# A change to a kernel

A Trainium2 kernel in raw Bass for eight cores. Each change is traced through the code before it is run; then its result is given, and at the end why.

## The inputs

From the reference program:

~~~python
kernel_name = 'mk_seq_postln_d1_jaxref_2048_932df3'
def setup_inputs(seed: int = 0):
    np.random.seed(seed)
    _w = jnp.asarray
    def _L0_attn_setup():
        import jax, jax.numpy as jnp
        import numpy as np
        B, S, D = (2, 2048, 2048)
        H, KVH, DH = (16, 4, 128)
        WIN = 128
        THETA = 10000.0
        def _rotate_half(t):
            half = t.shape[-1] // 2
            return jnp.concatenate([-t[..., half:], t[..., :half]], axis=-1)
        def _rope_tables(seq_len, head_dim, theta, dtype):
            inv_freq = 1.0 / theta ** (jnp.arange(0, head_dim, 2, dtype=jnp.float32) / head_dim)
            freqs = jnp.arange(seq_len, dtype=jnp.float32)[:, None] * inv_freq[None, :]
            cos = jnp.repeat(jnp.cos(freqs), 2, axis=-1).astype(dtype)
            sin = jnp.repeat(jnp.sin(freqs), 2, axis=-1).astype(dtype)
            return (cos[None, :, None, :], sin[None, :, None, :])
        key = jax.random.key(seed)
        ks = jax.random.split(key, 5)
        return {'x': jax.random.normal(ks[0], (B, S, D), dtype=jnp.float32), 'Wq': jax.random.normal(ks[1], (H * DH, D), dtype=jnp.float32) * 0.02, 'Wk': jax.random.normal(ks[2], (KVH * DH, D), dtype=jnp.float32) * 0.02, 'Wv': jax.random.normal(ks[3], (KVH * DH, D), dtype=jnp.float32) * 0.02, 'Wo': jax.random.normal(ks[4], (D, H * DH), dtype=jnp.float32) * 0.02}
    _L0_attn_in = _L0_attn_setup()
    def _L0_ffn_setup():
        import jax, jax.numpy as jnp
        import numpy as np
        _FP4_LUT = jnp.array([0.0, 0.5, 1.0, 1.5, 2.0, 3.0, 4.0, 6.0, -0.0, -0.5, -1.0, -1.5, -2.0, -3.0, -4.0, -6.0], dtype=jnp.float32)
        GROUP_SIZE = 128
        EPS = 1e-06
        def _dequant_fp4(packed_i32, scales_f16, group_size):
            out_f, in_p = packed_i32.shape
            w = packed_i32.astype(jnp.uint32)
            shifts = jnp.arange(8, dtype=jnp.uint32) * 4
            nib = w[:, :, None] >> shifts & jnp.uint32(15)
            vals = _FP4_LUT[nib.astype(jnp.int32)].reshape(out_f, in_p * 8)
            s = scales_f16.astype(jnp.float32).T
            s_full = jnp.repeat(s, group_size, axis=1)
            return vals * s_full
        key = jax.random.key(seed)
        k1, k2, k3, k4, k5 = jax.random.split(key, 5)
        B, S, H, I = (4, 2048, 2048, 5632)
        x = jax.random.normal(k1, (B, S, H), dtype=jnp.float32)
        gate_up_packed = jax.random.randint(k2, (2 * I, H // 8), 0, 2147483647, dtype=jnp.int32)
        gate_up_scales = jax.random.uniform(k3, (H // GROUP_SIZE, 2 * I), dtype=jnp.float32).astype(jnp.float16)
        down_packed = jax.random.randint(k4, (H, I // 8), 0, 2147483647, dtype=jnp.int32)
        down_scales = jax.random.uniform(k5, (I // GROUP_SIZE, H), dtype=jnp.float32).astype(jnp.float16)
        return {'x': x, 'gate_up_packed': gate_up_packed, 'gate_up_scales': gate_up_scales, 'down_packed': down_packed, 'down_scales': down_scales}
    _L0_ffn_in = _L0_ffn_setup()
    _d = {
        "L0_attn_x": _L0_attn_in["x"],
        "L0_attn_Wq": _L0_attn_in["Wq"],
        "L0_attn_Wk": _L0_attn_in["Wk"],
        "L0_attn_Wv": _L0_attn_in["Wv"],
        "L0_attn_Wo": _L0_attn_in["Wo"],
        "L0_ffn_gate_up_packed": _L0_ffn_in["gate_up_packed"],
        "L0_ffn_gate_up_scales": _L0_ffn_in["gate_up_scales"],
        "L0_ffn_down_packed": _L0_ffn_in["down_packed"],
        "L0_ffn_down_scales": _L0_ffn_in["down_scales"],
    }
    _x0 = _d["L0_attn_x"]
    _d["L0_attn_x"] = jax.random.normal(jax.random.fold_in(jax.random.key(seed), 1), (4, 4096, 2048), dtype=_x0.dtype)
    del _x0
    return _d
~~~

## The kernel

This version passes the check below. Parts that the changes do not touch are left out, as marked.

~~~python
import numpy as np
import ml_dtypes
import concourse.bass as bass
import concourse.mybir as mybir
from concourse.bass_utils import run_bass_kernel_spmd
F32 = mybir.dt.float32
BF16 = mybir.dt.bfloat16
F16 = mybir.dt.float16
U16 = mybir.dt.uint16
AF = mybir.ActivationFunctionType
ALU = mybir.AluOpType
AX = mybir.AxisListType
BF = ml_dtypes.bfloat16
S = 4096
D = 2048
NH, KVH, DH = 16, 4, 128
II = 5632
NT = 16
SCALE = float(DH ** -0.5)
UP14 = float(2.0 ** 14)
NEG = -1e30
ORD = [13, 15, 14, 12, 11, 10, 9, 8, 7, 6, 5, 4, 3, 2, 1, 0]
NBLK = [min(2 * i + 3, 32) for i in range(NT)]
pi_d = np.array([4 * (p % 512) + p // 512 for p in range(D)])
pi_j = np.array([4 * (p % 1408) + p // 1408 for p in range(II)])
JOBS = []
for _kind, _sp in [("KV", 0), ("KV", 1), ("Q", 0), ("Q", 1)] + [
        (_k, _s) for _s in range(2, 8) for _k in ("KV", "Q")]:
    if _kind == "Q":
        JOBS += [("Q", _sp, _x) for _x in range(8)]
    elif _sp == 0:
        JOBS += [("K", 0, _x) for _x in range(4)] + [("V", 0, _x) for _x in range(4)]
    else:
        for _x in range(4):
            JOBS += [("K", _sp, _x), ("V", _sp, _x)]
NJ = len(JOBS)
ROPE_RANK = []
# ... lines 38 to 41 left out
NROPE = _n
JOB_END = {}
for _n, _j in enumerate(JOBS):
    JOB_END[(_j[0], _j[1])] = _n + 1
ROPES_BY = {k: ROPE_RANK[e - 1] + 1 for k, e in JOB_END.items() if k[0] != "V"}
NU = 4 * NT
NROW = 4 * NU
U_BLK = [NBLK[ORD[u // 4]] for u in range(NU)]
U_CH = [(n + 7) // 8 for n in U_BLK]
U_PAIR = [(n + 1) // 2 for n in U_BLK]
CH0 = [0]
for _r in range(NROW):
    CH0.append(CH0[-1] + U_CH[_r // 4])
PAIR0 = [0]
for _u in range(NU):
    PAIR0.append(PAIR0[-1] + U_PAIR[_u])
NPAIR = PAIR0[-1]
PAIR_UNIT = [u for u in range(NU) for _ in range(U_PAIR[u])]
def on_dve(g):
    return g % 4 == 3
DVE_EV, ACT_EV = [0], [0]
for _g in range(NPAIR):
    DVE_EV.append(DVE_EV[-1] + on_dve(_g))
    ACT_EV.append(ACT_EV[-1] + (not on_dve(_g)))
def pieces(n):
    if n <= 17:
        return [(0, 128 * n)]
    return [(0, 2048), (2048, 128 * n)]
NWJ = 32
W_SLOT = [152 + p * 105 // (4 * NWJ) for p in range(4 * NWJ)]
PLAN = []
for _s in range(NROW + 9):
    q = [("Q", c) for c in range(U_CH[_s // 4])] if _s < NROW else []
    p = []
    if _s >= 5:
        u, quarter = divmod(_s - 5, 4)
        if u < NU:
            a = U_PAIR[u] * quarter // 4
            b = U_PAIR[u] * (quarter + 1) // 4
            p = [("T", PAIR0[u] + x) for x in range(a, b)]
    m = sorted([((i + 0.45) / len(q), e) for i, e in enumerate(q)]
               + [((i + 0.5) / len(p), e) for i, e in enumerate(p)]
               + [((i + 0.6) / W_SLOT.count(_s), ("W", W_SLOT.index(_s) + i))
                  for i in range(W_SLOT.count(_s))], key=lambda z: z[0])
    row = []
    for _, e in m:
        row.append(e)
        if e[0] == "T" and e[1] >= 2:
            row.append(("A", e[1] - 2))
    if _s == NROW + 8:
        row += [("A", NPAIR - 2), ("A", NPAIR - 1)]
    PLAN.append(row)
NSEQ = 264
LAST = 259
def build_program():
    nc = bass.Bass("TRN2", target_bir_lowering=False)
    def inp(name, shape, dt):
        return nc.dram_tensor(name, shape, dt, kind="ExternalInput").ap()
# ... lines 100 to 111 left out
    out_t = nc.dram_tensor("out_t", [NT, 128, D], F32, kind="ExternalOutput").ap()
    qd = nc.dram_tensor("qd", [8, 128, NH, 2, 128], BF16, kind="Internal").ap()
    rd = nc.dram_tensor("rd", [NU, 128, 4], F32, kind="Internal").ap()
    ond = nc.dram_tensor("ond", [NT, 128, NH, 128], BF16, kind="Internal").ap()
    r1d = nc.dram_tensor("r1d", [8, 128, D], F32, kind="Internal").ap()
    x2d = nc.dram_tensor("x2d", [NT, 128, D], F32, kind="Internal").ap()
    x2Td = nc.dram_tensor("x2Td", [8, 128, 16, 128], BF16, kind="Internal").ap()
    yd = nc.dram_tensor("yd", [8, 128, D], F32, kind="Internal").ap()
    def sb(name, kb, shape, dt):
        return nc.alloc_sbuf_tensor_at(name, shape, dt, offset=16512 + int(kb * 1024))
    Ks = [sb(f"K{s}", 4 * s, [128, 4, 512], BF16) for s in range(8)]
    Vs = [sb(f"V{s}", 32 + 4 * s, [128, 4, 512], BF16) for s in range(8)]
    wk = sb("wk", 64, [128, 16, 512], BF16)
    wv = sb("wv", 80, [128, 16, 512], BF16)
    wq = sb("wq", 96, [128, 16, 16, 128], BF16)
    xs = [sb(f"xs{b}", 160 + 16 * b, [128, 16, 512], BF16) for b in range(2)]
    tab = [sb(f"tab{b}", 192 + 4 * b, [128, 2, 512], F32) for b in range(2)]
    t1 = sb("t1", 200, [128, 512], F32)
    qtmp = [sb(f"qtmp{b}", 202 + b, [128, 512], BF16) for b in range(2)]
    Qst = [sb(f"Qst{b}", 204 + b, [128, 2, 2, 128], BF16) for b in range(2)]
    Sbig = [sb(f"Sbig{b}", 64 + 16 * b, [128, 4096], F32) for b in range(2)]
    Pbig = [sb(f"Pbig{b}", 96 + 8 * b, [128, 4096], BF16) for b in range(8)]
    Ssml = [sb(f"Ssml{b}", 64 + 8.5 * b, [128, 2176], F32) for b in range(2)]
    Psml = [sb(f"Psml{b}", 81 + 4.25 * b, [128, 2176], BF16) for b in range(8)]
    Qt = [sb(f"Qt{b}", 160 + 4 * b, [128, NH, 128], BF16) for b in range(2)]
    mask = [sb(f"mask{b}", 168 + 0.5 * b, [128, 2, 128], BF16) for b in range(2)]
    PTs = [sb(f"PTs{b}", 176 + 2 * b, [128, 512], F32) for b in range(4)]
    Ost = [sb(f"Ost{b}", 184 + 4 * b, [128, NH, 128], BF16) for b in range(2)]
    Rsb = [sb(f"Rsb{b}", 192 + 2 * b, [128, 128, 4], F32) for b in range(2)]
    WO_KB = [116 + 4 * x for x in range(11)] + [20, 24, 28] + [52, 56]
    wo = [sb(f"wo{h}", WO_KB[h], [128, D], BF16) for h in range(NH)]
    On = [sb(f"On{b}", kb, [128, NH, 128], BF16) for b, kb in enumerate((196, 200))]
    Oraw = [sb(f"Oraw{b}", 170 + 2 * b, [128, 512], F32) for b in range(2)]
    xw = [sb(f"xw{b}", 60 + 2 * b, [128, 512], F32) for b in range(2)]
    rL1 = sb("rL1", 96, [128, D], F32)
    stg = [sb(f"stg{b}", kb, [128, 512], F32) for b, kb in enumerate((174, 204))]
    xres = [sb(f"xres{b}", 8 * b, [128, D], F32) for b in range(2)]
    r1 = [sb(f"r1{b}", 160 + 8 * b, [128, D], F32) for b in range(2)]
# ... lines 150 to 156 left out
    X = [sb(f"X{b}", 40 + 2 * b, [128, 1024], U16) for b in range(4)]
# ... lines 158 to 163 left out
    x2f = [sb(f"x2f{b}", X2F_KB[b], [128, D], F32) for b in range(8)]
    yb = sb("yb", 204, [128, 8, 4, 6], F32)
    zb = sb("zb", 204.75, [128, 2, 4, 6], F32)
    junk = sb("junk", 205, [128, 512], BF16)
    ident = sb("ident", 206, [128, 128], BF16)
    pswap = sb("pswap", 206.25, [128, 128], BF16)
    identf = sb("identf", 169, [128, 128], F32)
    mm = sb("mm", 206.5, [128, 4, 4], F32)
    mneg = sb("mneg", 206.5625, [128, 4], F32)
    lp = sb("lp", 206.625, [128, 2, 4, 2], F32)
    lsum = sb("lsum", 206.6875, [128, 2, 4], F32)
    rr = sb("rr", 206.75, [128, 2, 4], F32)
    sb1 = sb("sb1", 206.8125, [128, 2, 4, 6], F32)
    mv = sb("mv", 207.0, [128, 2, 2], F32)
    ve = sb("ve", 207.0625, [128, 2], F32)
    vi = sb("vi", 207.09375, [128, 2], F32)
    rstd = sb("rstd", 207.125, [128, 2], F32)
    ymv = sb("ymv", 207.1875, [128, 8, 2], F32)
    ysq = sb("ysq", 207.25, [128, 8], F32)
# ... lines 183 to 194 left out
    sem = nc.alloc_semaphore
    dCon, dWv = sem("dCon"), sem("dWv")
    dX0 = [sem(f"dX0_{c}") for c in range(4)]
    dWk = [sem(f"dWk{c}") for c in range(4)]
    dWq = [sem(f"dWq{c}") for c in range(4)]
    dX = [sem("dXa"), sem("dXb")]
    dTab = [sem("dTabA"), sem("dTabB")]
    dQs = [sem("dQsA"), sem("dQsB")]
    tJ, tSw, aA, vC, vR = sem("tJ"), sem("tSw"), sem("aA"), sem("vC"), sem("vR")
    dQt = [sem("dQtA"), sem("dQtB")]
    dMk = [sem("dMkA"), sem("dMkB")]
    dIf = sem("dIf")
    dRw = [sem("dRwA"), sem("dRwB")]
    dRr = [sem("dRrA"), sem("dRrB")]
    dOs = [sem("dOsA"), sem("dOsB")]
    tQK, tT, tAV = sem("tQK"), sem("tT"), sem("tAV")
    vS, vM, vL, vRc, vEv = sem("vS"), sem("vM"), sem("vL"), sem("vRc"), sem("vEv")
    aE, aEv = sem("aE"), sem("aEv")
    dWo = [sem(f"dWo{h}") for h in range(NH)]
    dOr = [sem(f"dOr{b}") for b in range(2)]
    dXw = [sem("dXwA"), sem("dXwB")]
    dWs = [sem("dWsA"), sem("dWsB")]
# ... lines 217 to 240 left out
    vZ, vZb, vZm, vZe, vZi = sem("vZ"), sem("vZb"), sem("vZm"), sem("vZe"), sem("vZi")
    aYr, aZr, aZb, aN = sem("aYr"), sem("aZr"), sem("aZb"), sem("aN")
    def bf(ap):
        return ap.bitcast(BF16)
    def own_blocks(ap):
        return ap.rearrange("p (t o q) -> p t o q", t=2, o=2)[:, :, 1, :]
    def S_row(s):
        return (Sbig if s < 128 else Ssml)[s % 2]
    def P_row(s):
        return (Pbig if s < 128 else Psml)[s % 8]
    EPI = {140 + 9 * j: j for j in range(8)}
    def y_count(p, dg, tt):
        if p == 1 and dg == 3:
            return 28 + tt + 1
        return 4 * (4 * p + dg) + tt // 2 + 1
    with (
        nc.psum_tensor("ps", [128, 4096], F32) as ps,
        nc.Block() as blk,
    ):
        def bank(b):
            return ps[:, 512 * b:512 * b + 512]
        def sbuf2(k):
            return ps[:, 1024 * (k % 2):1024 * (k % 2) + 1024]
        def x2_row(x):
            return r1[1] if x % 2 else (r1[0], rL1)[x // 2 % 2]
        def xt_bank(x):
            y, m = divmod(x, 2)
            return 4 * (y % 2) + 2 * m if x < 14 else 4 + 2 * m
        def pt(g):
            return bank(4 + g % 2)
        def pair_rows(g):
            u = PAIR_UNIT[g]
            return 64 * min(2, U_BLK[u] - 2 * (g - PAIR0[u]))
        @blk.tensor
        def _(te):
            te.wait_ge(dCon, 32)
            def swap(j):
                q = ROPE_RANK[j]
                te.wait_ge(aA, j + 1)
                if q >= 2:
                    te.wait_ge(vR, q - 1)
                te.matmul(bank(4 + q % 2), pswap[:], qtmp[q % 2][:],
                          start=True, stop=True).then_inc(tSw, 1)
            for j, (kind, sp, x) in enumerate(JOBS):
                out = bank(j % 4)
                if kind == "K" and sp >= 1 and x == 0:
# ... lines 287 to 291 left out
                if j >= 4:
                    if JOBS[j - 4][0] == "V":
                        te.wait_ge(aA, j - 3)
                    else:
                        te.wait_ge(vR, ROPE_RANK[j - 4] + 1)
                if kind == "K":
                    for c in range(16):
# ... lines 299 to 308 left out
                else:
                    for hh in range(2):
                        for c in range(16):
                            ins = te.matmul(out[:, 256 * hh:256 * hh + 256],
                                            wq[:, 2 * x + hh, c, :],
                                            own_blocks(xs[sp % 2][:, c, :]),
                                            start=(c == 0), stop=(c == 15))
                ins.then_inc(tJ, 1)
                if j >= 1 and JOBS[j - 1][0] != "V":
                    swap(j - 1)
            swap(NJ - 1)
            te.wait_ge(aA, NJ)
            te.wait_ge(vR, NROPE)
            for s in range(NROW + 9):
                for kind, e in PLAN[s]:
                    if kind == "Q":
                        u, hh = divmod(s, 4)
                        k, g = divmod(u, 4)
                        n = CH0[s] + e
                        if hh == 0 and g == 0 and e == 0:
                            te.wait_ge(dQt[k % 2], 16 * (k // 2 + 1))
                            te.wait_ge(dMk[k % 2], 16 * (k // 2 + 1))
                        if n >= 2:
                            te.wait_ge(vS, n - 1)
                        b1 = min(8 * e + 8, U_BLK[u])
                        for b0 in range(8 * e, b1, 4):
                            w = 128 * (min(b0 + 4, b1) - b0)
                            c0 = 128 * (b0 - 8 * e)
                            masked = [0] if b0 == 0 else []
                            if b0 <= U_BLK[u] - 1 < b0 + 4 and ORD[k] != 15:
                                masked.append(U_BLK[u] - 1)
                            ins = te.matmul(
                                sbuf2(n)[:, c0:c0 + w], Qt[k % 2][:, 4 * g + hh, :],
                                Ks[b0 // 4][:, g, :w], start=True, stop=not masked)
                            for b in masked:
                                c1 = 128 * (b - 8 * e)
                                ins = te.matmul(
                                    sbuf2(n)[:, c1:c1 + 128], ident[:],
                                    mask[k % 2][:, int(b > 0), :],
                                    start=False, stop=(b == masked[-1]))
                        ins.then_inc(tQK, 1)
                    elif kind == "T":
                        u = PAIR_UNIT[e]
                        if e == PAIR0[u]:
                            te.wait_ge(aE, 4 * u + 4)
                        if e >= 2:
                            if on_dve(e - 2):
                                te.wait_ge(vEv, DVE_EV[e - 1])
                            else:
                                te.wait_ge(aEv, ACT_EV[e - 1])
                        j, n = e - PAIR0[u], pair_rows(e)
                        if e == 0:
                            te.wait_ge(dIf, 16)
                        for hh in range(4):
                            ins = te.transpose(
                                pt(e)[:n, 128 * hh:128 * hh + 128],
                                P_row(4 * u + hh).ap().bitcast(F32)[:, 128 * j:128 * j + n],
                                identf[:])
                        ins.then_inc(tT, 1)
                    elif kind == "W":
                        job, part = divmod(e, 4)
                        k, dg = divmod(job, 4)
                        if part == 0:
                            if dg == 0:
                                te.wait_ge(dOr[k % 2], 16 * (k // 2 + 1))
                            if job >= 1:
                                te.wait_ge(vWe, job)
                        for h in range(4 * part, 4 * part + 4):
                            if job == 0:
                                te.wait_ge(dWo[h], 16)
                            ins = te.matmul(bank(7), On[k % 2][:, h, :],
                                            wo[h][:, 512 * dg:512 * dg + 512],
                                            start=(h == 0), stop=(h == NH - 1))
                        if part == 3:
                            ins.then_inc(tW, 1)
                    else:
                        u = PAIR_UNIT[e]
                        if on_dve(e):
                            te.wait_ge(vEv, DVE_EV[e + 1])
                        else:
                            te.wait_ge(aEv, ACT_EV[e + 1])
                        if e == PAIR0[u] and u >= 1:
                            te.wait_ge(aO, u)
                        j, n = e - PAIR0[u], pair_rows(e)
                        g = u % 4
                        both = bf(PTs[e % 4][:n, :]).rearrange("p (q t) -> p q t", t=2)
                        for t in range(2):
                            ins = te.matmul(bank(6),
                                            Vs[j // 2][:n, 2 * (j % 2) + t,
                                                       128 * g:128 * g + 128],
                                            both[:, :, t], start=(j == 0 and t == 0),
                                            stop=(j == U_PAIR[u] - 1 and t == 1))
                        ins.then_inc(tAV, 1)
            def x2_transposes(x):
                y, m = divmod(x, 2)
                te.wait_ge(aXb, x + 1)
                for c in range(16):
                    dst = bf(bank(xt_bank(x) + c // 8))
                    ins = te.transpose(dst[:, 128 * (c % 8):128 * (c % 8) + 128],
                                       x2b[m][:, 128 * c:128 * c + 128], ident[:])
                    if c % 8 == 7:
                        ins.then_inc(tXT, 1)
            te.wait_ge(aO, NU)
            te.wait_ge(vWe, NWJ)
            for y in range(8):
                k = 8 + y
                te.wait_ge(dOr[k % 2], 16 * (k // 2 + 1))
                for half in range(2):
# ... lines 417 to 419 left out
                    for h in range(NH):
                        for dg in (2 * half, 2 * half + 1):
                            ins = te.matmul(bank(4 * (y % 2) + dg), On[k % 2][:, h, :],
                                            wo[h][:, 512 * dg:512 * dg + 512],
                                            start=(h == 0), stop=(h == NH - 1))
# ... lines 425 to 430 left out
            for t in range(LAST):
                p, v = divmod(t, 132)
                te.wait_ge(vDec, t + 1)
                wt = bf(dec[t % 5][:])
                if v < 88:
                    m, up = divmod(v, 2)
# ... lines 437 to 448 left out
                    if m >= 2:
                        te.wait_ge(vH if up else aSl, 2 * (gm - 1))
                    for n in range(4):
                        for b in range(4):
# ... lines 453 to 458 left out
                else:
                    dg, b = divmod(v - 88, 11)
                    for n in range(4):
                        for tt in range(8):
                            if b == 0 and n == 0:
                                if dg >= 1:
                                    q = 4 * (4 * p + dg - 1) + tt // 2 + 1
                                    te.wait_ge(vY if tt % 2 else aY, q)
                                elif tt == 0:
                                    te.wait_ge(vH, 88 * (p + 1))
                            ins = te.matmul(bank(tt),
                                            hT[:, 11 * n + b, 128 * tt:128 * tt + 128],
                                            wt[:, n, :], start=(b == 0 and n == 0),
                                            stop=(b == 10 and n == 3))
                ins.then_inc(tU, 1)
            for tt in range(8):
                for t in range(LAST, NSEQ):
# ... lines 476 to 478 left out
                    for n in range(4):
                        ins = te.matmul(bank(tt), hT[:, 11 * n + b, 128 * tt:128 * tt + 128],
                                        bf(dec[t % 5][:])[:, n, :], start=False,
                                        stop=(b == 10 and n == 3))
                ins.then_inc(tL, 1)
        @blk.scalar
        def _(sc):
            for j, (kind, sp, x) in enumerate(JOBS):
                q = ROPE_RANK[j]
                sc.wait_ge(tJ, j + 1)
                if kind == "V":
                    sc.activation(Vs[sp][:, x, :], bank(j % 4), AF.Copy).then_inc(aA, 1)
                else:
                    if q >= 2:
                        sc.wait_ge(tSw, q - 1)
                    sc.activation(qtmp[q % 2][:], bank(j % 4), AF.Copy).then_inc(aA, 1)
            def exp_piece(s, x):
                u, hh = divmod(s, 4)
                a, b = pieces(U_BLK[u])[x]
                last = x == len(pieces(U_BLK[u])) - 1
                if x == 0:
                    sc.wait_ge(vM, s + 1)
                    if s == 128:
                        sc.wait_ge(aE, 128)
                    if hh == 0 and u >= 2:
                        sc.wait_ge(tT, PAIR0[u - 1])
                        sc.wait_ge(vRc, u - 1)
                ins = sc.activation(P_row(s)[:, a:b], S_row(s)[:, a:b], AF.Exp,
                                    bias=mneg[:, s % 4:s % 4 + 1], scale=-1.0,
                                    accum_out=lp[:, u % 2, hh, x:x + 1])
                if last:
                    ins.then_inc(aE, 1)
            for s in range(NROW + 9):
                todo = list(range(len(pieces(U_BLK[(s - 1) // 4])))) if 1 <= s <= NROW else []
                if todo:
                    exp_piece(s - 1, todo.pop(0))
                seen = 0
                for kind, e in PLAN[s]:
                    if kind == "A" and e + 1 == PAIR0[PAIR_UNIT[e] + 1]:
                        u = PAIR_UNIT[e]
                        sc.wait_ge(tAV, PAIR0[u + 1])
                        if u >= 2:
                            sc.wait_ge(gO, u - 1)
                        sc.activation(Oraw[u % 2][:], bank(6), AF.Copy).then_inc(aO, 1)
                    if kind != "T" or on_dve(e):
                        continue
                    if seen == 1 and todo:
                        exp_piece(s - 1, todo.pop(0))
                    seen += 1
                    sc.wait_ge(tT, e + 1)
                    if e >= 4:
                        sc.wait_ge(tAV, e - 3)
                    n = pair_rows(e)
                    sc.activation(PTs[e % 4][:n, :], pt(e)[:n, :], AF.Copy).then_inc(aEv, 1)
                if todo:
                    exp_piece(s - 1, todo.pop(0))
            def x2_cast(x):
                sc.wait_ge(vX2, x + 1)
                if x >= 2:
                    sc.wait_ge(tXT, 2 * (x - 1))
                sc.activation(x2b[x % 2][:], x2_row(x)[:], AF.Copy).then_inc(aXb, 1)
            def x2T_evac(x):
                y, m = divmod(x, 2)
                if m and y >= 2:
                    sc.wait_ge(dX2s[y % 2], 16 * (y // 2))
                for half in range(2):
                    sc.wait_ge(tXT, 2 * x + half + 1)
                    if m == 0:
                        dst = x2T[:, 8 * half:8 * half + 8, 128 * y:128 * y + 128]
                    else:
                        dst = x2s[y % 2][:, 8 * half:8 * half + 8, :]
                    src = bf(bank(xt_bank(x) + half))
                    sc.activation(dst, src.rearrange("p (c q) -> p c q", q=128),
                                  AF.Copy).then_inc(aXT, 1)
            def x2_rstd(x):
                sc.wait_ge(vVi, x + 1)
                sc.activation(rstd[:, x % 2:x % 2 + 1], vi[:, x % 2:x % 2 + 1],
                              AF.Sqrt).then_inc(aRs, 1)
# ... lines 557 to 562 left out
            def y_squares(tt, dg):
                sc.wait_ge(vY if tt % 2 and dg < 3 else aY, y_count(1, dg, tt))
                q = 8 * dg + tt
                if q >= 1:
                    sc.wait_ge(aYq, q)
                sc.activation(junk[:], yres[tt][:, 512 * dg:512 * dg + 512], AF.Square,
                              accum_out=yq[:, tt, dg:dg + 1]).then_inc(aYq, 1)
            def y_rstd(j):
                if j is None:
                    sc.wait_ge(vYi, 1)
                    sc.activation(yr[:], yi[:], AF.Sqrt).then_inc(aYr, 1)
                else:
                    sc.wait_ge(vYi, j + 2)
                    sc.activation(yr[:, j:j + 1], yi[:, j:j + 1], AF.Sqrt).then_inc(aYr, 1)
            def normalise(p, j):
                gj = 8 * p + j
                dst = yep[j % 2] if p == 0 else yres[j]
                sc.wait_ge(vZi, gj + 1)
                sc.activation(zr[:, j % 2:j % 2 + 1], zi[:, j % 2:j % 2 + 1],
                              AF.Sqrt).then_inc(aZr, 1)
                sc.wait_ge(aZr, gj + 1)
                sc.activation(zbi[:, j % 2:j % 2 + 1], zn[:, j % 2:j % 2 + 1], AF.Copy,
                              scale=zr[:, j % 2:j % 2 + 1]).then_inc(aZb, 1)
                sc.wait_ge(aZb, gj + 1)
                sc.activation(dst[:], dst[:], AF.Identity, bias=zbi[:, j % 2:j % 2 + 1],
                              scale=zr[:, j % 2:j % 2 + 1]).then_inc(aN, 1)
            for t in range(NSEQ):
# ... lines 590 to 599 left out
                elif v >= 88 and (v - 88) % 11 == 10 and t < LAST:
                    dg = (v - 88) // 11
                    sc.wait_ge(tU, t + 1)
                    for tt in range(0, 8, 2):
# ... lines 604 to 608 left out
                        else:
                            dst = yres[tt][:, 512 * dg:512 * dg + 512]
                            if dg == 0 and tt == 0:
                                sc.wait_ge(dOut[0], 64)
                                sc.wait_ge(dOut[1], 64)
                        sc.activation(dst, bank(tt), AF.Copy, scale=UP14).then_inc(aY, 1)
                    if p == 1:
                        for tt in range(8):
# ... lines 617 to 631 left out
        def _(v):
            for j, (kind, sp, x) in enumerate(JOBS):
# ... lines 634 to 638 left out
                cos, sin = tab[sp % 2][:, 0, :], tab[sp % 2][:, 1, :]
                src, swp = bank(j % 4), bank(4 + q % 2)
                if kind == "Q":
                    cos = own_blocks(cos).unsqueeze(1).broadcast_to([128, 2, 2, 128])
                    sin = own_blocks(sin).unsqueeze(1).broadcast_to([128, 2, 2, 128])
                    src = src.rearrange("p (h t q) -> p h t q", h=2, t=2)
                    swp = swp.rearrange("p (h t q) -> p h t q", h=2, t=2)
                    tmp = t1[:].rearrange("p (h t q) -> p h t q", h=2, t=2)
                    n = 8 * sp + x
                    dst = Qst[n % 2][:]
                else:
                    tmp = t1[:]
                    dst = Ks[sp][:, x, :]
                v.wait_ge(tSw, q + 1)
                if q >= 1:
                    v.wait_ge(vR, q)
                v.tensor_tensor(tmp, swp, sin, ALU.mult)
                v.tensor_tensor(src, src, cos, ALU.mult).then_inc(vC, 1)
                v.wait_ge(vC, q + 1)
                if kind == "Q" and n >= 2:
                    v.wait_ge(dQs[n % 2], 16 * (n // 2))
                v.tensor_tensor(dst, src, tmp, ALU.add).then_inc(vR, 1)
            v.wait_ge(tJ, NJ)
            def l_recip(u):
                if u >= 2:
                    v.wait_ge(dRw[u % 2], 16 * (u // 2))
                v.wait_ge(vL, u + 1)
                v.reciprocal(rr[:, u % 2, :], lsum[:, u % 2, :]).then_inc(vRc, 1)
            for s in range(NROW + 9):
                u, hh = divmod(s, 4)
                need_l = s >= 5 and (s - 5) % 4 == 0 and (s - 5) // 4 < NU
                if need_l:
                    ul = (s - 5) // 4
                    np_ = len(pieces(U_BLK[ul]))
                    v.wait_ge(aE, 4 * ul + 4)
                    v.tensor_reduce(lsum[:, ul % 2, :], lp[:, ul % 2, :, :np_], AX.X,
                                    ALU.add).then_inc(vL, 1)
                for kind, e in PLAN[s]:
                    if kind == "Q":
                        n = CH0[s] + e
                        wid = 128 * (min(8 * e + 8, U_BLK[u]) - 8 * e)
                        if e == 0 and s >= 2:
                            v.wait_ge(aE, s - 1)
                        v.wait_ge(tQK, n + 1)
                        v.tensor_scalar(S_row(s)[:, 1024 * e:1024 * e + wid],
                                        sbuf2(n)[:, :wid], -SCALE, None, ALU.mult, ALU.min,
                                        accum_out=mm[:, s % 4, e:e + 1]).then_inc(vS, 1)
                    elif kind == "T" and on_dve(e):
                        v.wait_ge(tT, e + 1)
                        if e >= 4:
                            v.wait_ge(tAV, e - 3)
                        n = pair_rows(e)
                        v.tensor_copy(PTs[e % 4][:n, :], pt(e)[:n, :]).then_inc(vEv, 1)
                    elif kind == "W" and e % 4 == 3:
                        job = e // 4
                        v.wait_ge(tW, job + 1)
                        v.wait_ge(dXw[job % 2], 16 * (job // 2 + 1))
                        if job >= 2:
                            v.wait_ge(dWs[job % 2], 16 * (job // 2))
                        v.tensor_tensor(stg[job % 2][:], bank(7), xw[job % 2][:],
                                        ALU.add).then_inc(vWe, 1)
                    if need_l:
                        need_l = False
                        l_recip(ul)
                if need_l:
                    l_recip(ul)
                if s < NROW:
                    v.wait_ge(vS, CH0[s + 1])
                    v.tensor_reduce(mneg[:, s % 4:s % 4 + 1], mm[:, s % 4, :U_CH[u]], AX.X,
                                    ALU.min).then_inc(vM, 1)
            def x2_finish(x):
                v.wait_ge(vBn, x + 1)
                v.bn_aggr(mv[:, x % 2, :], sb1[:, x % 2, :, :]).then_inc(vMv, 1)
                v.wait_ge(vMv, x + 1)
                v.tensor_scalar(ve[:, x % 2:x % 2 + 1], mv[:, x % 2, 1:2], 1e-5, None,
                                ALU.add).then_inc(vVe, 1)
                v.wait_ge(vVe, x + 1)
                v.reciprocal(vi[:, x % 2:x % 2 + 1], ve[:, x % 2:x % 2 + 1]).then_inc(vVi, 1)
                v.wait_ge(aRs, x + 1)
                v.tensor_scalar(x2_row(x)[:], x2_row(x)[:], mv[:, x % 2, 0:1],
                                rstd[:, x % 2:x % 2 + 1], ALU.subtract,
                                ALU.mult).then_inc(vX2, 1)
# ... lines 721 to 745 left out
            def dequant(t):
# ... lines 747 to 749 left out
                if t == 0:
                    v.wait_ge(tAV, NPAIR)
                    v.wait_ge(dX2c, 64)
                words = X[t % 4][:, 0:512]
# ... lines 754 to 772 left out
            def y_stats(dg):
                for tt in range(8):
                    v.wait_ge(vY if tt % 2 else aY, y_count(0, dg, tt))
                    v.bn_stats(yb[:, tt, dg, :], yst[tt][:]).then_inc(vYb, 1)
# ... lines 777 to 789 left out
            def y_scale_last(j):
                v.wait_ge(aYq, 25 + j)
                v.tensor_reduce(ya[:, j:j + 1], yq[:, j, :], AX.X, ALU.add).then_inc(vYa, 1)
                v.wait_ge(vYa, j + 1)
                v.tensor_scalar(ye[:, j:j + 1], ya[:, j:j + 1], 1.0 / D, 1e-6, ALU.mult,
                                ALU.add).then_inc(vYe, 1)
                v.wait_ge(vYe, j + 2)
                v.reciprocal(yi[:, j:j + 1], ye[:, j:j + 1]).then_inc(vYi, 1)
# ... lines 798 to 810 left out
            def z_stats(p, j):
                gj = 8 * p + j
                z = yep[j % 2] if p == 0 else yres[j]
                v.wait_ge(vZ, gj + 1)
                for dg in range(4):
                    ins = v.bn_stats(zb[:, j % 2, dg, :], z[:, 512 * dg:512 * dg + 512])
                ins.then_inc(vZb, 1)
# ... lines 818 to 887 left out
        def _(gp):
            for c in range(4):
                gp.dma_start(out=xs[0][:, 4 * c:4 * c + 4, :], in_=x_in[0, c]
                             ).then_inc(dX0[c], 16)
                gp.dma_start(out=wk[:, 4 * c:4 * c + 4, :], in_=wk_in[c]
                             ).then_inc(dWk[c], 16)
            gp.dma_start(out=wv[:], in_=wv_in[:, :, :]).then_inc(dWv, 16)
            gp.dma_start(out=xs[1][:].rearrange("p (a c) q -> p a c q", a=4),
                         in_=x_in[1].rearrange("a p c q -> p a c q")).then_inc(dX[1], 16)
            for c in range(4):
                gp.dma_start(out=wq[:, 4 * c:4 * c + 4, :, :], in_=wq_in[c]
                             ).then_inc(dWq[c], 16)
            for sp in range(2, 8):
                gp.wait_ge(tJ, JOB_END[("Q", sp - 2)])
                gp.dma_start(out=xs[sp % 2][:].rearrange("p (a c) q -> p a c q", a=4),
                             in_=x_in[sp].rearrange("a p c q -> p a c q")
                             ).then_inc(dX[sp % 2], 16)
            for u in range(NU):
                k, g = divmod(u, 4)
                if u == 32:
                    gp.wait_ge(tQK, CH0[128])
                    gp.wait_ge(tT, PAIR0[32])
                    gp.wait_ge(tAV, PAIR0[32])
                    for h in range(NH):
                        gp.dma_start(out=wo[h][:], in_=wo_in[h]).then_inc(dWo[h], 16)
                gp.wait_ge(aO, u + 1)
                gp.wait_ge(dRr[u % 2], 16 * (u // 2 + 1))
                if g == 0 and k >= 2:
                    gp.wait_ge(dOs[k % 2], 16 * (k // 2))
                gp.tensor_tensor(Ost[k % 2][:, 4 * g:4 * g + 4, :],
                                 Oraw[u % 2][:].rearrange("p (h q) -> p h q", h=4),
                                 Rsb[u % 2][:].rearrange("p q h -> p h q"),
                                 ALU.mult).then_inc(gO, 1)
        @blk.sync
        def _(sy):
# ... lines 923 to 926 left out
            def load_q(k):
                i = ORD[k]
                for b in range(2):
                    sy.wait_ge(dQs[b], 16 * (4 * (i // 2 + 1)))
                if k >= 2:
                    sy.wait_ge(tQK, CH0[16 * (k - 1)])
                sy.dma_start(out=Qt[k % 2][:], in_=qd[i // 2][:, :, i % 2, :]
                             ).then_inc(dQt[k % 2], 16)
                sy.dma_start(out=mask[k % 2][:], in_=masks_in[i]).then_inc(dMk[k % 2], 16)
            for j, (kind, sp, x) in enumerate(JOBS):
                if kind == "Q":
                    n = 8 * sp + x
                    sy.wait_ge(vR, ROPE_RANK[j] + 1)
                    sy.dma_start(out=qd[sp][:, 2 * x:2 * x + 2, :, :], in_=Qst[n % 2][:]
                                 ).then_inc(dQs[n % 2], 16)
# ... lines 942 to 944 left out
                if kind == "Q" and sp == 7 and x == 0:
                    sy.wait_ge(tJ, JOB_END[("Q", 6)])
                    load_q(0)
                    sy.dma_start(out=identf[:], in_=identf_in[:, :]).then_inc(dIf, 16)
            load_q(1)
            def load_on(k):
                sy.wait_ge(dOs[k % 2], 16 * (k // 2 + 1))
                if 2 <= k < 10:
                    sy.wait_ge(tW, 4 * (k - 1))
                elif k >= 10:
                    sy.wait_ge(tWo, 2 * (k - 9))
                sy.dma_start(out=On[k % 2][:], in_=ond[k]).then_inc(dOr[k % 2], 16)
            def load_xw(job):
                k, dg = divmod(job, 4)
                if job >= 2:
                    sy.wait_ge(vWe, job - 1)
                sy.dma_start(out=xw[job % 2][:],
                             in_=xres_in[ORD[k]][:, 512 * dg:512 * dg + 512]
                             ).then_inc(dXw[job % 2], 16)
            stored = 0
            for s in range(NROW + 9):
                u = (s - 5) // 4
                if s >= 5 and (s - 5) % 4 == 0 and u < NU:
                    k, g = divmod(u, 4)
                    sy.wait_ge(vRc, u + 1)
                    sy.dma_start(out=rd[u], in_=rr[:, u % 2, :]).then_inc(dRw[u % 2], 16)
                    sy.wait_ge(dRw[u % 2], 16 * (u // 2 + 1))
                    if u >= 2:
                        sy.wait_ge(gO, u - 1)
                    else:
                        sy.wait_ge(vR, NROPE)
                    sy.dma_start(out=Rsb[u % 2][:],
                                 in_=rd[u].unsqueeze(0).broadcast_to([128, 128, 4])
# ... lines 978 to 980 left out
                    if g == 1 and k >= 1:
                        sy.wait_ge(gO, 4 * k)
                        sy.dma_start(out=ond[k - 1], in_=Ost[(k - 1) % 2][:]
                                     ).then_inc(dOs[(k - 1) % 2], 16)
                    if u == 34:
                        sy.wait_ge(tAV, PAIR0[32])
                        for b in range(2):
                            load_on(b)
                            load_xw(b)
                while stored < NWJ and W_SLOT[4 * stored + 3] < s:
                    sy.wait_ge(vWe, stored + 1)
                    sy.dma_start(out=r1d[stored // 4][:, 512 * (stored % 4):
                                                      512 * (stored % 4) + 512],
                                 in_=stg[stored % 2][:]).then_inc(dWs[stored % 2], 16)
                    if stored + 2 < NWJ:
                        load_xw(stored + 2)
                    if stored % 4 == 3 and stored // 4 + 2 < 8:
                        load_on(stored // 4 + 2)
                    stored += 1
            def load_xres(y):
                if y >= 2:
                    sy.wait_ge(vW, 4 * (y - 1))
                sy.dma_start(out=xres[y % 2][:], in_=xres_in[ORD[8 + y]]
                             ).then_inc(dXr[y % 2], 16)
            def load_r1(y):
                if y >= 2:
                    sy.wait_ge(dX2c if y % 2 else dX2[0], 16 * (y // 2))
                    sy.wait_ge(aXb, 2 * y - 3)
                sy.dma_start(out=x2_row(2 * y)[:], in_=r1d[y]).then_inc(dRl[y % 2], 16)
            def load_unit(t):
                if t >= 4:
                    sy.wait_ge(vDec, t - 3)
                sy.dma_start(out=X[t % 4][:], in_=units_in[t % 132]).then_inc(dU[t % 4], 16)
            load_on(8)
            load_on(9)
            sy.wait_ge(tQK, CH0[NROW])
            load_xres(0)
            load_xres(1)
# ... lines 1019 to 1044 left out
            def load_ep(j):
                if j >= 1:
                    sy.wait_ge(vZ, j)
                else:
                    for tt in range(8):
                        sy.wait_ge(dY[tt], 64)
                if j >= 2:
                    sy.wait_ge(dOut[j % 2], 16 * (j // 2))
                sy.dma_start(out=yep[j % 2][:], in_=yd[j]).then_inc(dYe[j % 2], 16)
                sy.dma_start(out=x2e[:], in_=x2d[j]).then_inc(dXe, 16)
# ... lines 1055 to 1096 left out
def _rope_tables():
    inv_freq = 1.0 / (10000.0 ** (np.arange(0, DH, 2, dtype=np.float32) / DH))
    freqs = np.arange(S, dtype=np.float32)[:, None] * inv_freq[None, :]
    cos = np.repeat(np.cos(freqs), 2, axis=-1).astype(np.float32).T.copy()
    sin = np.repeat(np.sin(freqs), 2, axis=-1).astype(np.float32).T.copy()
    sin_eff = sin.copy()
    sin_eff[:64] *= -1.0
    return cos, sin_eff
def _positions(par):
    return list(range(32)) if par else [31] + list(range(31))
def _masks(par):
    out = np.zeros((NT, 128, 2, 128), np.float32)
    tri = np.where(np.arange(128)[None, :] <= np.arange(128)[:, None], 0.0, NEG)
    pos = _positions(par)
    for i in range(NT):
        t = 2 * i + par
        for p in range(NBLK[i]):
            if pos[p] <= t:
                continue
            assert p in (0, NBLK[i] - 1)
            out[i, :, int(p > 0), :] = tri if pos[p] == t + 1 else NEG
    return out.astype(BF)
# ... lines 1119 to 1188 left out
~~~

## The check

Each version is built for the chip and then run in the instruction-level simulator with its race detector on. The run must end, and the outputs must be finite and agree with the reference within bounds. A version can fail by a data race, a semaphore race, a deadlock, NaN or inf, wrong values, a read of memory that it has not written, or a refusal by the build. The simulator fills memory that was never written with NaN and refuses most reads of bytes that still belong to an earlier tile.

## Change 1, to the kernel above

~~~diff
--- before.py
+++ after.py
@@ -63,9 +63,13 @@
 for _g in range(NPAIR):
     DVE_EV.append(DVE_EV[-1] + on_dve(_g))
     ACT_EV.append(ACT_EV[-1] + (not on_dve(_g)))
-def pieces(n):
+def by_dma(u, hh):
+    return u < 32 and hh == 0
+def pieces(n, dma=False):
     if n <= 17:
         return [(0, 128 * n)]
+    if dma and n % 2:
+        return [(0, 2048), (2048, 128 * n - 128), (128 * n - 128, 128 * n)]
     return [(0, 2048), (2048, 128 * n)]
 NWJ = 32
 W_SLOT = [152 + p * 105 // (4 * NWJ) for p in range(4 * NWJ)]
@@ -130,7 +134,9 @@
     qtmp = [sb(f"qtmp{b}", 202 + b, [128, 512], BF16) for b in range(2)]
     Qst = [sb(f"Qst{b}", 204 + b, [128, 2, 2, 128], BF16) for b in range(2)]
     Sbig = [sb(f"Sbig{b}", 64 + 16 * b, [128, 4096], F32) for b in range(2)]
-    Pbig = [sb(f"Pbig{b}", 96 + 8 * b, [128, 4096], BF16) for b in range(8)]
+    Pbig = [sb(f"Pbig{b}", 96 + 8 * b, [128, 4096], BF16) for b in range(6)]
+    Pd = sb("Pd", 144, [128, 4096], BF16)
+    Td = [sb(f"Td{b}", kb, [128, 32, 128], BF16) for b, kb in enumerate((152, 196))]
     Ssml = [sb(f"Ssml{b}", 64 + 8.5 * b, [128, 2176], F32) for b in range(2)]
     Psml = [sb(f"Psml{b}", 81 + 4.25 * b, [128, 2176], BF16) for b in range(8)]
     Qt = [sb(f"Qt{b}", 160 + 4 * b, [128, NH, 128], BF16) for b in range(2)]
@@ -170,7 +176,7 @@
     identf = sb("identf", 169, [128, 128], F32)
     mm = sb("mm", 206.5, [128, 4, 4], F32)
     mneg = sb("mneg", 206.5625, [128, 4], F32)
-    lp = sb("lp", 206.625, [128, 2, 4, 2], F32)
+    lp = sb("lp", 207.75, [128, 2, 4, 3], F32)
     lsum = sb("lsum", 206.6875, [128, 2, 4], F32)
     rr = sb("rr", 206.75, [128, 2, 4], F32)
     sb1 = sb("sb1", 206.8125, [128, 2, 4, 6], F32)
@@ -204,6 +210,8 @@
     dQt = [sem("dQtA"), sem("dQtB")]
     dMk = [sem("dMkA"), sem("dMkB")]
     dIf = sem("dIf")
+    dPT = sem("dPT")
+    gLp = sem("gLp")
     dRw = [sem("dRwA"), sem("dRwB")]
     dRr = [sem("dRrA"), sem("dRrB")]
     dOs = [sem("dOsA"), sem("dOsB")]
@@ -247,7 +255,10 @@
     def S_row(s):
         return (Sbig if s < 128 else Ssml)[s % 2]
     def P_row(s):
-        return (Pbig if s < 128 else Psml)[s % 8]
+        if s >= 128:
+            return Psml[s % 8]
+        u, hh = divmod(s, 4)
+        return Pbig[(3 * u + hh - 1) % 6] if hh else Pd
     EPI = {140 + 9 * j: j for j in range(8)}
     def y_count(p, dg, tt):
         if p == 1 and dg == 3:
@@ -359,9 +370,11 @@
                         j, n = e - PAIR0[u], pair_rows(e)
                         if e == 0:
                             te.wait_ge(dIf, 16)
-                        for hh in range(4):
+                        h0 = 1 if u < 32 else 0
+                        for hh in range(h0, 4):
+                            c0 = 128 * (hh - h0)
                             ins = te.transpose(
-                                pt(e)[:n, 128 * hh:128 * hh + 128],
+                                pt(e)[:n, c0:c0 + 128],
                                 P_row(4 * u + hh).ap().bitcast(F32)[:, 128 * j:128 * j + n],
                                 identf[:])
                         ins.then_inc(tT, 1)
@@ -391,13 +404,20 @@
                             te.wait_ge(aO, u)
                         j, n = e - PAIR0[u], pair_rows(e)
                         g = u % 4
-                        both = bf(PTs[e % 4][:n, :]).rearrange("p (q t) -> p q t", t=2)
+                        w = 384 if u < 32 else 512
+                        both = bf(PTs[e % 4][:n, :w]).rearrange("p (q t) -> p q t", t=2)
+                        if u < 32 and j == 0:
+                            te.wait_ge(dPT, 16 * (u + 1))
                         for t in range(2):
-                            ins = te.matmul(bank(6),
-                                            Vs[j // 2][:n, 2 * (j % 2) + t,
-                                                       128 * g:128 * g + 128],
-                                            both[:, :, t], start=(j == 0 and t == 0),
-                                            stop=(j == U_PAIR[u] - 1 and t == 1))
+                            val = Vs[j // 2][:n, 2 * (j % 2) + t, 128 * g:128 * g + 128]
+                            first = j == 0 and t == 0
+                            last = j == U_PAIR[u] - 1 and t == 1
+                            ins = te.matmul(bank(6)[:, 512 - w:512], val, both[:, :, t],
+                                            start=first, stop=last and u >= 32)
+                            if u < 32:
+                                ins = te.matmul(bank(6)[:, 0:128], val,
+                                                Td[u % 2][:n, 2 * j + t, :],
+                                                start=False, stop=last)
                         ins.then_inc(tAV, 1)
             def x2_transposes(x):
                 y, m = divmod(x, 2)
@@ -494,22 +514,38 @@
                     sc.activation(qtmp[q % 2][:], bank(j % 4), AF.Copy).then_inc(aA, 1)
             def exp_piece(s, x):
                 u, hh = divmod(s, 4)
-                a, b = pieces(U_BLK[u])[x]
-                last = x == len(pieces(U_BLK[u])) - 1
+                mine = by_dma(u, hh)
+                a, b = pieces(U_BLK[u], mine)[x]
+                last = x == len(pieces(U_BLK[u], mine)) - 1
                 if x == 0:
                     sc.wait_ge(vM, s + 1)
                     if s == 128:
                         sc.wait_ge(aE, 128)
+                    if s == 0:
+                        sc.wait_ge(gLp, 2)
+                    if mine and u >= 1:
+                        sc.wait_ge(dPT, 16 * u)
                     if hh == 0 and u >= 2:
+                        sc.wait_ge(vRc, u - 1)
+                    if hh == (1 if u < 32 else 0) and u >= 2:
                         sc.wait_ge(tT, PAIR0[u - 1])
-                        sc.wait_ge(vRc, u - 1)
-                ins = sc.activation(P_row(s)[:, a:b], S_row(s)[:, a:b], AF.Exp,
+                if mine:
+                    m = min(b - a, 256)
+                    src = S_row(s)[:, a:b].rearrange("p (g j t) -> p g t j", t=2, j=m // 2)
+                    dst = Pd[:, a:a + max(b - a, 256)].rearrange(
+                        "p (g t j) -> p g t j", t=2, j=128)[:, :, :, :m // 2]
+                else:
+                    src, dst = S_row(s)[:, a:b], P_row(s)[:, a:b]
+                ins = sc.activation(dst, src, AF.Exp,
                                     bias=mneg[:, s % 4:s % 4 + 1], scale=-1.0,
                                     accum_out=lp[:, u % 2, hh, x:x + 1])
                 if last:
                     ins.then_inc(aE, 1)
             for s in range(NROW + 9):
-                todo = list(range(len(pieces(U_BLK[(s - 1) // 4])))) if 1 <= s <= NROW else []
+                todo = []
+                if 1 <= s <= NROW:
+                    up, hp = divmod(s - 1, 4)
+                    todo = list(range(len(pieces(U_BLK[up], by_dma(up, hp)))))
                 if todo:
                     exp_piece(s - 1, todo.pop(0))
                 seen = 0
@@ -529,8 +565,9 @@
                     if e >= 4:
                         sc.wait_ge(tAV, e - 3)
                     n = pair_rows(e)
-                    sc.activation(PTs[e % 4][:n, :], pt(e)[:n, :], AF.Copy).then_inc(aEv, 1)
-                if todo:
+                    w = 384 if PAIR_UNIT[e] < 32 else 512
+                    sc.activation(PTs[e % 4][:n, :w], pt(e)[:n, :w], AF.Copy).then_inc(aEv, 1)
+                while todo:
                     exp_piece(s - 1, todo.pop(0))
             def x2_cast(x):
                 sc.wait_ge(vX2, x + 1)
@@ -669,7 +706,7 @@
                 need_l = s >= 5 and (s - 5) % 4 == 0 and (s - 5) // 4 < NU
                 if need_l:
                     ul = (s - 5) // 4
-                    np_ = len(pieces(U_BLK[ul]))
+                    np_ = len(pieces(U_BLK[ul], ul < 32))
                     v.wait_ge(aE, 4 * ul + 4)
                     v.tensor_reduce(lsum[:, ul % 2, :], lp[:, ul % 2, :, :np_], AX.X,
                                     ALU.add).then_inc(vL, 1)
@@ -688,7 +725,8 @@
                         if e >= 4:
                             v.wait_ge(tAV, e - 3)
                         n = pair_rows(e)
-                        v.tensor_copy(PTs[e % 4][:n, :], pt(e)[:n, :]).then_inc(vEv, 1)
+                        w = 384 if PAIR_UNIT[e] < 32 else 512
+                        v.tensor_copy(PTs[e % 4][:n, :w], pt(e)[:n, :w]).then_inc(vEv, 1)
                     elif kind == "W" and e % 4 == 3:
                         job = e // 4
                         v.wait_ge(tW, job + 1)
@@ -902,6 +940,9 @@
                 gp.dma_start(out=xs[sp % 2][:].rearrange("p (a c) q -> p a c q", a=4),
                              in_=x_in[sp].rearrange("a p c q -> p a c q")
                              ).then_inc(dX[sp % 2], 16)
+            gp.memset(lp[:], 0.0).then_inc(gLp, 1)
+            gp.wait_ge(tJ, NJ)
+            gp.memset(Pd[:, 3584:4096], 0.0).then_inc(gLp, 1)
             for u in range(NU):
                 k, g = divmod(u, 4)
                 if u == 32:
@@ -987,6 +1028,15 @@
                         for b in range(2):
                             load_on(b)
                             load_xw(b)
+                if s % 4 == 2 and s < 128:
+                    u = s // 4
+                    sy.wait_ge(aE, 4 * u + 1)
+                    if u >= 2:
+                        sy.wait_ge(tAV, PAIR0[u - 1])
+                    elif u == 1:
+                        sy.wait_ge(vR, NROPE)
+                    sy.dma_start_transpose(out=Td[u % 2][:, :2 * U_PAIR[u], :],
+                                           in_=Pd[:, :256 * U_PAIR[u]]).then_inc(dPT, 16)
                 while stored < NWJ and W_SLOT[4 * stored + 3] < s:
                     sy.wait_ge(vWe, stored + 1)
                     sy.dma_start(out=r1d[stored // 4][:, 512 * (stored % 4):
~~~

### Trace

1. Hunks in order.
- `by_dma(u, hh)` is true for head 0 of units 0..31; `pieces` gains a third piece for odd n.
- `Pbig` shrinks to 6 buffers (96..144 KB); `Pd` is new at 144..152; `Td` is new at 152..160 and 196..204.
- `lp` moves to 207.75 with three slots per head.
- Semaphores `dPT` and `gLp` are added.
- `P_row` is remapped.
- T steps of u<32 transpose heads 1..3 into 384 columns of `pt`; A steps use w=384 plus a `Td` matmul into `bank(6)[:, 0:128]`.
- `exp_piece` gets new waits and permuted APs; `while todo` replaces `if todo`.
- ACT and DVE evacuate :w columns; `np_` changes.
- gpsimd zeroes `lp` and part of `Pd`.
- sync issues one transposing DMA per unit u<32.

2. Do the pieces divide? Units 0..31 have k=0..7, ORD 13,15,14,12,11,10,9,8, so n is 29,32,31,27,25,23,21,19, all above 17. For n=29: (0,2048), (2048,3584), (3584,3712). The middle widths 1536, 1792 (n=31) and 256 (n=19) are multiples of 256. With m=256 the source is [128,g,2,128] and dst the same. The last piece has m=128, j=64; dst takes `Pd[:, 3584:3840]` cut to [128,1,2,64], equal to the source. For n=31 the end is 3840+256=4096, inside `Pd`. Shapes agree.

3. Does the layout match V? Score column 256g+2j+t goes to `Pd` column 256g+128t+j. The transpose of 128-column chunk c=2g+t gives `Td[j, 2g+t, q]` = P[q, 256g+2j+t]. In the PE path the fp32 word j holds columns 2j and 2j+1, and `both[:, :, t]` picks t, so row j of pair g is column 256g+2j+t as well. Both multiply the same `val`. In an odd last pair n=64, and `Td[:64]` takes j<64, exactly what the short piece wrote.

4. Are unwritten bytes read? The transpose reads all of `256 * U_PAIR[u]`. For u=0 that is 3840 columns; the short piece leaves gaps in 3584..3840. `gp.memset(Pd[:, 3584:4096], 0.0)` fills them. For k=2 (n=31) the gaps sit in 3840..4096, also written by k=1 with n=32. For n=27 the gap at 3328.. holds earlier finite values. ACT at s=0 has `sc.wait_ge(gLp, 2)`, and both memsets precede that. The gap rows are cut by `[:n]` anyway.

5. Is the `Pd` memset safe against `wq` (96..160)? `gp.wait_ge(tJ, NJ)` precedes it, so every Q job has completed its matmuls. `Td[0]` at 152..160 is written for u=0 after `aE` 1, which follows ACT's wait for tJ NJ. `Td[1]` lies over `tab[1]`, `t1` and `qtmp`; u=1 waits `vR, NROPE`, and the last rope follows its tSw and its reads of `t1` and `tab`.

6. Later owners of these bytes. `On` at 196 and 200 covers `Td[1]`; the load at u==34 follows `tAV, PAIR0[32]`, which includes the last `Td` matmul of unit 31. `wo` at 116..160 covers part of Pbig, `Pd` and `Td[0]`; gpsimd waits tQK to CH0[128] and tT and tAV to PAIR0[32], and te itself waited dPT 16·32 before those AV, so the DMA read of `Pd` is done too.

7. Pbig reuse. Slot (3u+hh-1)%6: u=0 uses 0,1,2, u=1 uses 3,4,5, u=2 uses 0,1,2 again. The wait for tT PAIR0[u-1] moved to hh==1, the first row that writes Pbig, and covers unit u-2. At the change to Psml, u=32 hh=0 waits PAIR0[31]. `Psml[3]` (93.75..98) and 4..7 (up to 115) touch Pbig 0..2, held by u=30, whose transposes are under that bound. Pbig 3..5 start at 120. Closed.

8. `Pd` and `Td` handover. Exp for u≥1 head 0 waits dPT 16u, so the previous transpose is done; the sync DMA waits aE 4u+1, so all pieces of that row are written. `Td[u%2]` waits tAV PAIR0[u-1], units up to u-2. Only one transpose is in flight on `dPT`, because transpose u+1 needs an exp that waited for transpose u; 16(u+1) cannot be met by another DMA's partial increments. The DMA page of the Trainium skill warns of exactly that sharing, and here it cannot arise.

9. Deadlock? Trip u=1: sync at s=6 needs aE 5 (ACT iteration 5). ACT iteration 5 needs dPT 16, issued at sync s=2 after aE 1. Middle u=10: sync at s=42 needs aE 41 and tAV PAIR0[9]; T of unit 8 runs at s=37..40 and its A steps end by about s=41. ACT at iteration 41 needs dPT 160, from sync s=38, needing tAV PAIR0[8], complete around s=37. te's first A of unit 10 is in s=45, after sync s=42. Sync's earlier block at s=41 needs vRc 10 and gO 8, both from earlier units. Last u=31: sync s=126, AV past 129. Lines 978 to 980 are left out, so what they issue is not traced. No cycle appears in the printed lines.

10. PSUM bank 6. For j=0, t=0 the 384-column matmul has start=True; by the PSUM page of the Trainium skill this clears the bits of the whole 2 KiB bank on the written quadrants. Output partitions are the 128 V columns, so all quadrants. The `Td` matmul with start=False then finds clear bits on 0:128 and overwrites, even over NaN in u=0. At t=1 both add. The order keeps the clearing matmul first. A new unit waits `aO, u` first. The 384-column group of u<32 never sets stop; the same page says `last_mm` has no effect on the data.

11. `pt` and PTs widths. PE writes `[:n, 0:384]`, both evacuations read `[:w]` with w=384, and `both` gives 768/2 = 384 moving columns for an output 128..511, heads 1..3 in order. `Oraw` then holds heads 0..3.

12. `lp`. End: 207.75 KB = 212736, plus 96 = 212832 bytes; with base 16512 it is 229344, under 229376. Lines 183 to 194 are left out, so neighbours there cannot be compared; the printed small tensors end at 207.28125. Slot 2 of heads 1..3 stays zero from the memset; head 0 writes it whenever `np_` is 3. k=1 has np_=2, and u≥32 has one piece. DVE reads after aE, which follows gLp. Reuse still waits vRc at hh==0.

13. Operands. The DMA transpose is bf16, on SP, into SBUF, 128 partitions, with 32-byte aligned offsets (16512 is 516·32): the stated constraints hold. No other transposing DMA is printed. gpsimd touches only SBUF. How the exp's accumulator treats three free dims: the ScalarE table page of the Trainium skill adds results along the free dim, and every element is still visited once.

14. Weighing. No step yields a fault that is met on any schedule. The riskiest new access is the SP transpose reading `Pd` while ACT refills it; `sc.wait_ge(dPT, 16 * u)` closes it, with `te.wait_ge(dPT, 16 * (u + 1))` on the reader side. Residual doubt lies in the builder's handling of the 3-D transposed output, the accumulated 4-D exp and the two interleaved groups in bank 6. The forecast is a pass.

Verdict before the run: it passes the check (chance of passing: 77 in 100).

### Result

The version passed the check. It also gave the right result on a Trainium2 chip.

## Why change 1 passed

A near version read memory that it had not written, or went out of bounds:

~~~text
RuntimeError: Attempt to read data for sbuf tensor Pd_79 (id: 42) accessed memory that's potentially conflicting with
  - wq_61 (line 125, 
~~~

From that version to this one:

~~~diff
--- before.py
+++ after.py
@@ -414,9 +414,9 @@
                             last = j == U_PAIR[u] - 1 and t == 1
                             ins = te.matmul(bank(6)[:, 512 - w:512], val, both[:, :, t],
-                                            start=first, stop=last)
+                                            start=first, stop=last and u >= 32)
                             if u < 32:
                                 ins = te.matmul(bank(6)[:, 0:128], val,
                                                 Td[u % 2][:n, 2 * j + t, :],
-                                                start=first, stop=last)
+                                                start=False, stop=last)
                         ins.then_inc(tAV, 1)
             def x2_transposes(x):
@@ -523,5 +523,5 @@
                         sc.wait_ge(aE, 128)
                     if s == 0:
-                        sc.wait_ge(gLp, 1)
+                        sc.wait_ge(gLp, 2)
                     if mine and u >= 1:
                         sc.wait_ge(dPT, 16 * u)
@@ -942,4 +942,6 @@
                              ).then_inc(dX[sp % 2], 16)
             gp.memset(lp[:], 0.0).then_inc(gLp, 1)
+            gp.wait_ge(tJ, NJ)
+            gp.memset(Pd[:, 3584:4096], 0.0).then_inc(gLp, 1)
             for u in range(NU):
                 k, g = divmod(u, 4)
~~~

The weakest place is the first transposing DMA. Unit 0 has 29 blocks, so `in_=Pd[:, :256 * U_PAIR[u]]` reads 3840 columns. The last exp piece writes only 3584..3648 and 3712..3776; columns 3648..3712 and 3776..3840 receive nothing from ACT, and the bytes belonged to `wq` at 96..160 KB.

The line that keeps this right is `gp.memset(Pd[:, 3584:4096], 0.0)`, placed after `gp.wait_ge(tJ, NJ)` so that the last `wq` matmul is done, and awaited by ACT through `sc.wait_ge(gLp, 2)`. Sync's `aE` wait then orders the DMA behind the memset too. Later units find bytes already written under the name `Pd`.

The near version lacked the memset and waited only for `gLp` 1. It also gave the `Td` matmul `start=first`, a separate fault that the message does not report: by the PSUM page of the Trainium skill that second clearing of the bank's bits would make the t = 1 matmul on the 384 columns overwrite instead of add, and `start=False` removes it, as step 10 reasons. Its message names a read of `Pd_79` that conflicts with `wq_61`; it does not name the reading instruction, but the transposing DMA is the only printed instruction that reads `Pd`, and unit 0's is the first to run. The rule comes from the stated check: most reads of bytes that still belong to an earlier tile are refused. The values there would not have mattered, since `Td[u % 2][:n, 2 * j + t, :]` with n = 64 drops those rows. The near version's values on a chip: not run.

The trace in hindsight. The forecast was right. Step 4 decided it: it asked which bytes of the 3840 columns nobody writes and closed it with the memset; step 5 closed that memset against `wq`. Step 8's handover through `dPT` holds on recount. Step 12's byte end, 229344 under 229376, recounts correctly, but its freedom from neighbours rested on left-out lines, as did step 9's account of lines after the `Rsb` load. The result settles the open doubts of step 14 for this version: the 3-D transposed output, the exp with accumulator over permuted operands, and the two matmul groups in bank 6 passed the simulator and, by the separate run, gave the right result on the chip.

To carry over. When a compute step into a reused buffer is read back by a whole-block DMA transpose, compare the columns written with the columns read for the shortest last piece, and check that a write under the new name, ordered after the old owner's last read, fills the gaps.
